# A change to a kernel

A Trainium2 kernel in raw Bass. Each change is traced through the code before it is run; then its result is given, and at the end why.

## The inputs

From the reference program:

~~~python
kernel_name = 'mk_early_fusion_d2_tok_img256_r4_e532ba'
~~~

The reference program's inputs, by name, type and shape:

~~~text
x: float32 [4, 64, 128, 64]
txt: float32 [4, 77, 64]
L0_tok_W: float32 [64, 1152]
L0_attn_Wq: float32 [64, 64]
L0_attn_bq: float32 [64]
L0_attn_Wk: float32 [64, 64]
L0_attn_bk: float32 [64]
L0_attn_Wv: float32 [64, 64]
L0_attn_bv: float32 [64]
L0_attn_Wg: float32 [64, 192]
L0_attn_bg: float32 [192]
L0_attn_input_bias: float32 [64]
L0_attn_norm_scale: float32 [64]
L0_ffn_Wr: float32 [64, 8]
L0_ffn_br: float32 [8]
L0_ffn_W1: float32 [8, 64, 64]
L0_ffn_b1: float32 [8, 64]
L0_ffn_g1: float32 [8, 64]
L0_ffn_be1: float32 [8, 64]
L0_ffn_m1: float32 [8, 64]
L0_ffn_v1: float32 [8, 64]
L0_ffn_W2: float32 [8, 64, 64]
L0_ffn_b2: float32 [8, 64]
L0_ffn_g2: float32 [8, 64]
L0_ffn_be2: float32 [8, 64]
L0_ffn_m2: float32 [8, 64]
L0_ffn_v2: float32 [8, 64]
L0_ffn_Wo: float32 [8, 64, 64]
L0_ffn_bo: float32 [8, 64]
L1_attn_W_in: float32 [256, 64]
L1_attn_conv_w: float32 [128, 4]
L1_attn_conv_b: float32 [128]
L1_attn_W_xproj: float32 [80, 128]
L1_attn_W_dt: float32 [128, 16]
L1_attn_b_dt: float32 [128]
L1_attn_A_log: float32 [128, 32]
L1_attn_D: float32 [128]
L1_attn_W_out: float32 [64, 128]
L1_attn_W_ff1: float32 [32, 64]
L1_attn_b_ff1: float32 [32]
L1_attn_W_ff2: float32 [64, 32]
L1_attn_b_ff2: float32 [64]
L1_ffn_attention_mask: float32 [8, 1, 1, 1024]
L1_ffn_wr: float32 [64, 1]
L1_ffn_br: float32 [1]
L1_ffn_w1: float32 [64, 256]
L1_ffn_b1: float32 [256]
L1_ffn_w2: float32 [256, 64]
L1_ffn_b2: float32 [64]
~~~

## The kernel

This version passes the check below. Parts that the changes do not touch are left out, as marked.

~~~python
import math
from contextlib import ExitStack
import numpy as np
import concourse.bass as bass
from concourse import mybir
F32 = mybir.dt.float32
BF16 = mybir.dt.bfloat16
ALU = mybir.AluOpType
ACT = mybir.ActivationFunctionType
AX_X = mybir.AxisListType.X
B, C, T, V = 4, 64, 128, 64
D = 64
PATCH, STRIDE, PAD = 16, 8, 8
NP_ = (T + PAD - PATCH) // STRIDE + 1
NF = PATCH // 2 + 1
assert PATCH == 2 * STRIDE and T == NP_ * STRIDE
RH = STRIDE // 2
TXT = 77
TOK = V * NP_
S = TOK + TXT
NPAIR = B // 2
L = 16
NC = -(-S // L)
SP = NC * L
NG = 3
G = SP // NG
CG = NC // NG
# ... lines 28 to 36 stand in the diff
NT = -(-S // 128)
LAST = S - 128 * (NT - 1)
# ... lines 39 to 54 stand in the diff
    for name, n in sizes:
        out[name] = (at, n)
        at += n
    return out, at
def build(nc, x, txt, wdft, wts, wexp, bn, out, dbg=None):
    lay, nw = places(WEIGHTS)
    elay, ne = places(EXPERTS)
    with ExitStack() as ctx:
        def sb(name, shape, dt=F32):
            return ctx.enter_context(nc.sbuf_tensor(name, shape, dt))
        sems = {}
        def s(name):
            if name not in sems:
                sems[name] = ctx.enter_context(nc.semaphore(name))
            return sems[name]
        PS = ctx.enter_context(nc.psum_tensor("PS", [128, 8, 512], F32))
        W_ = sb("weights", [128, nw])
        def w(name):
            a, n = lay[name]
            return W_[:, a:a + n]
        def col(name):
            a = lay["cols"][0] + COLS.index(name)
            return W_[:, a:a + 1]
        H = sb("hidden", [128, NPAIR, SP])
        pool_ = sb("pair_arrays", [128, 10, NPAIR, SP])
        P1, P2, P3, P4, P5, P6, P7, P8, P9, P10 = (pool_[:, i] for i in range(10))
        big = sb("big", [128, 2 * NPAIR * D * NC])
        Wt = sb("token_weights", [128, PATCH * 128])
# ... lines 83 to 90 stand in the diff
        aneg = sb("A_negative", [128, DS])
        wcol = sb("router_cols", [128, B, NT])
        one_bf = sb("ones_bf16", [128, 1], BF16)
        sel = sb("selected", [128, B * NT])
        lost = sb("later_beaten", [128, B * NT])
        ytmp = sb("y_rows", [128, 2, 4, D])
# ... lines 97 to 104 left out
        WV = [P4, P8]
# ... lines 106 to 116 left out
        INTER_BANKS = (4, 5, 0, 1, 2, 3)
# ... lines 118 to 133 left out
        wTb = P5[:, 1, 0:SP // 2].bitcast(BF16)
        wT = P5[:, 0, :]
        pick8 = big[:, ne:ne + E * 64].bitcast(BF16)
        tstart = [min(128 * j, SP - 128) for j in range(NT)]
# ... lines 138 to 165 stand in the diff
        RES = big[:, 0:B * NT * D].rearrange("p (b j d) -> p b j d", b=B, j=NT)
        beats = [big[:, 4096 + i * 640:4096 + i * 640 + SP // 2].bitcast(BF16) for i in range(3)]
        later = Wt[:, 0:SP]
        ROWS = [(128, [(b, 4 * i + j) for j in range(4)]) for b in range(B) for i in range(2)] + \
               [(LAST, [(b, NT - 1) for b in range(B)])]
        RANK_BANKS = (3, 6)
        RESID = [(p, j, nj, n) for p in range(NPAIR) for j, nj, n in ((0, 4, 128), (4, 4, 128), (NT - 1, 1, LAST))]
        groups = [(p, k) for p in range(NPAIR) for k in range(NG)]
        NGR = len(groups)
        def cols(k):
            return slice(k * G, (k + 1) * G)
        def half(b):
            return slice(64 * (b % 2), 64 * (b % 2) + 64)
        def block_pieces(b, h):
            b0, b1, b2 = TOK_BANKS[b]
# ... lines 181 to 183 left out
        def stepper(eng, name):
            n = [0]
            def step(ins):
                n[0] += 1
                ins.then_inc(s(name), 1)
                eng.wait_ge(s(name), n[0])
# ... lines 190 to 224 left out
            nc.vector.tensor_tensor(xc[:, p, cols(k)], xc[:, p, cols(k)], rs[:, p, cols(k)], ALU.mult).then_inc(s("ln_out"), 1)
# ... lines 226 to 279 left out
        def _(pe):
# ... lines 281 to 357 left out
                nc.tensor.transpose(PS[0:n, 6 + u % 2, 0:128], ve[:, p, t0:t0 + n], w("ident"))
                nc.tensor.transpose(PS[0:n, 6 + u % 2, 128:256], k_[:, p, t0:t0 + n], w("ident")).then_inc(s("rows_ps"), 1)
# ... lines 360 to 417 left out
                last = nc.tensor.transpose(PS[0:32, 5 + j // 4, (j % 4) * 128:(j % 4 + 1) * 128], parts[:, j, :], w("ident"))
# ... lines 419 to 430 left out
            def layer2(n):
# ... lines 432 to 434 left out
                for p in range(NPAIR):
                    last = nc.tensor.matmul(PS[:, 4 + p, 0:G], ew("E2", n % E), twin(h1b, n % 2)[:, p, :],
# ... lines 437 to 443 left out
            def layer3(n):
# ... lines 445 to 448 left out
                for p in range(NPAIR):
                    last = nc.tensor.matmul(PS[:, p, 0:G], ew("E3", e), twin(hwb, n % 2)[:, p, :],
                                            start=(e == 0), stop=False)
                    if e == E - 1:
                        pe.wait_ge(s("bias_weights"), 1)
                        last = nc.tensor.matmul(PS[:, p, 0:G], w("ebias"), wT[:, cols(k)], start=False, stop=True)
                last.then_inc(s("l3_ps"), 1)
# ... lines 456 to 464 left out
            layer3(NX - 1)
            def ready3(g):
                pe.wait_ge(s("ffn_out"), g % NG + 1)
# ... lines 468 to 547 stand in the diff
                    p, k = groups[g]
                    if g >= 2:
                        pe.wait_ge(s("mo_ev"), g - 1)
                    for b2 in range(2):
                        last = nc.tensor.matmul(PS[:, g % 2, 0:G], w("WoutT")[:, b2 * 128:(b2 + 1) * 128],
                                                batch_array(3, 2 * p + b2)[:, cols(k)], start=(b2 == 0), stop=(b2 == 1))
                    last.then_inc(s("mo_ps"), 1)
# ... lines 555 to 559 left out
                    nc.tensor.matmul(PS[:, 2 + (g - 1) % 2, 0:G], w("FF1"), P1[:, p, cols(k)],
                                     start=True, stop=True).then_inc(s("ff1_ps"), 1)
# ... lines 562 to 652 left out
        def _(act):
            step = stepper(act, "act_step")
            def f(o, i, fn, **kw):
                return nc.scalar.activation(o, i, fn, **kw)
# ... lines 657 to 745 left out
            for p in range(NPAIR):
                for i in range(IB):
                    c0, c1 = 1 + i * CB, min(1 + (i + 1) * CB, NC)
                    act.wait_ge(s("inter_ps"), p * IB + i + 1)
                    for b2 in range(2):
                        ins = f(WV[0][half(b2), p, c0 * L:c1 * L].rearrange("q (c r) -> q c r", r=L),
# ... lines 752 to 765 left out
            f(bns[:, :, :], bnw[:, 8:10, :], ACT.Sqrt, bias=EPS3).then_inc(s("bn_sd"), 1)
            act.wait_ge(s("logits"), 1)
            f(lg, lg, ACT.Exp).then_inc(s("gate_exp"), 1)
            act.wait_ge(s("bn_ready"), 1)
            act.wait_ge(s("ln_out"), 2 * NGR)
            def hidden1(n):
# ... lines 772 to 775 left out
                f(twin(h1b, n % 2), PS[:, 2:4, 0:G], ACT.Relu, bias=bnb[:, 0, e:e + 1],
                  scale=bns[:, 0, e:e + 1]).then_inc(s("h1_ev"), 1)
            def hidden2(n):
# ... lines 779 to 782 left out
                f(twin(h2b, n % 2), PS[:, 4:6, 0:G], ACT.Relu, bias=bnb[:, 1, e:e + 1],
                  scale=bns[:, 1, e:e + 1]).then_inc(s("h2_ev"), 1)
            hidden1(0)
            for n in range(NG * E):
                hidden2(n)
                if n + 1 < NG * E:
# ... lines 789 to 849 stand in the diff
                    act.wait_ge(s("mo_ps"), g + 1)
                    f(P1[:, p, cols(k)], PS[:, g % 2, 0:G], ACT.Copy).then_inc(s("mo_ev"), 1)
                if g >= 2:
                    p, k = groups[g - 2]
                    act.wait_ge(s("ff2_ps"), g - 1)
                    f(P4[:, p, cols(k)], PS[:, 4 + g % 2, 0:G], ACT.Sigmoid, bias=col("ff2b")).then_inc(s("ff2_ev"), 1)
            ln_act(act, 4, P1, P2, P3)
            def weight_columns(b):
                act.wait_ge(s("wcol_ps"), b + 1)
                f(wcol[:, b, 0:NT - 1], PS[:, 2, b * NT:b * NT + NT - 1], ACT.Copy)
                f(wcol[0:LAST, b, NT - 1:NT], PS[0:LAST, 2, b * NT + NT - 1:b * NT + NT], ACT.Copy).then_inc(s("wcol_ev"), 1)
            for b in range(B):
                for k in range(NG):
                    m = b * NG + k
                    act.wait_ge(s("wrow_ps"), m + 1)
                    f(wrow[b][:, cols(k)], PS[:, m % 2, 0:G], ACT.Identity, bias=col("br")).then_inc(s("wrow_ev"), 1)
# ... lines 866 to 868 left out
            def residual_part(i):
                pr, j0, nj, n = RESID[i]
                act.wait_ge(s("resid_ps"), i + 1)
                f(RES[0:n, 2 * pr:2 * pr + 2, j0:j0 + nj, :].rearrange("q b j d -> q j b d"),
                  PS[0:n, i % 2, 0:nj * 128].rearrange("q (j b d) -> q j b d", j=nj, b=2), ACT.Copy).then_inc(s("resid_ev"), 1)
            for b in range(B):
                for y in range(2 * NG):
                    m = b * 2 * NG + y
                    act.wait_ge(s("hid_ps"), m + 1)
                    f(hid[b][:, y // NG, cols(y % NG)], PS[:, 4 + m % 2, 0:G], ACT.Gelu_apprx_tanh,
                      bias=col("b1a" if y < NG else "b1b")).then_inc(s("hid_ready"), 1)
# ... lines 880 to 884 left out
        def _(pool):
# ... lines 886 to 913 left out
            for p in range(NPAIR):
                step(nc.gpsimd.memset((P8, P10)[p], 0.0))
                for b2 in range(2):
                    ins = nc.gpsimd.tensor_copy(qdiag[p][half(b2), :, b2], chunks(q_[half(b2), p, :]))
                ins.then_inc(s("qdiag_ready"), 1)
                pool.wait_ge(s("qdiag_ready"), p + 1)
            pool.wait_ge(s("states"), NPAIR)
            nc.gpsimd.tensor_copy(pick8.rearrange("p (e m) -> p e m", e=E),
                                  w("eyes8").unsqueeze(2).to_broadcast([128, E, 128])).then_inc(s("experts_zero"), 1)
            pool.wait_ge(s("gated"), NPAIR)
            pool.wait_ge(s("experts_zero"), 1)
# ... lines 925 to 957 stand in the diff
            nc.gpsimd.tensor_tensor(P4, H[:, :, :], P1, ALU.add).then_inc(s("residual"), 1)
        @block.vector
        def _(dve):
            step = stepper(dve, "dve_step")
# ... lines 962 to 969 stand in the diff
            nc.vector.memset(H[:, :, S:SP], 0.0).then_inc(s("txt_ev"), 1)
            dve.wait_ge(s("wtok_ps"), 1)
            for hh in range(2):
                for bank in range(-(-NOG // 4)):
                    o0 = bank * 4 * OG
# ... lines 975 to 978 left out
            def tokens_dve(b):
                dve.wait_ge(s("tok_shift"), b + 1)
                Hp = H[half(b), b // 2, 0:TOK].rearrange("q (v n) -> q n v", n=NP_)
                for bank, m, n, nm in block_pieces(b, b % 2):
                    ins = tt(Hp[:, n:n + nm], PS[half(b), bank, m * V:(m + nm) * V].rearrange("q (n v) -> q n v", v=V),
                             shifted[half(b), b // 2, n * V:(n + nm) * V].rearrange("q (n v) -> q n v", v=V), ALU.add)
                ins.then_inc(s("tokens"), 1)
# ... lines 986 to 988 left out
            ts(gbias[:, 0:1], gbias[:, 0:1], 0.1, None, ALU.mult).then_inc(s("gbias_ready"), 1)
# ... lines 990 to 1124 left out
            nc.vector.tensor_copy(wTb[0:32, SP - 128:SP], PS[0:32, 7, 0:128]).then_inc(s("gateT"), 1)
            dve.wait_ge(s("ln_out"), 2 * NGR)
            for n in range(NG * E + 1):
# ... lines 1128 to 1134 left out
                if n and n % E == 0:
                    k = n // E - 1
                    dve.wait_ge(s("l3_ps"), n)
                    tt(H[:, :, cols(k)], PS[:, 0:2, 0:G], H[:, :, cols(k)], ALU.add).then_inc(s("ffn_out"), 1)
            dve.wait_ge(s("ffn_out"), NG)
# ... lines 1140 to 1251 stand in the diff
                    p, k = groups[g - 1]
                    dve.wait_ge(s("ff1_ps"), g)
                    ts(P2[:, p, cols(k)], PS[:, 2 + (g - 1) % 2, 0:G], col("ff1b"), None,
                       ALU.add).then_inc(s("ff1_ev"), 1)
# ... lines 1256 to 1258 left out
                if g >= 2:
                    p, k = groups[g - 2]
                    dve.wait_ge(s("ff2_ev"), g - 1)
                    tt(H[:, p, cols(k)], H[:, p, cols(k)], P4[:, p, cols(k)], ALU.add).then_inc(s("mamba_out"), 1)
# ... lines 1263 to 1267 left out
            dve.wait_ge(s("ln_out"), 4 * NGR)
            dve.wait_ge(s("later_ready"), 1)
            sel3, lost3 = (a[:, :].rearrange("q (b j) -> q b j", b=B) for a in (sel, lost))
            def select(b):
                dve.wait_ge(s("rank_ps"), NT * (b + 1))
                dve.wait_ge(s("beats_ready"), NT * (b + 1))
                for a, n in ((slice(0, NT - 1), 128), (slice(NT - 1, NT), LAST)):
# ... lines 1275 to 1277 left out
                    last = tt(sv, sv, wcol[0:n, b, a], ALU.mult)
# ... lines 1279 to 1315 left out
def pack(inputs):
    f = {k: np.asarray(v) for k, v in inputs.items()}
    z = np.float32
    def diag2(a):
        o = np.zeros((2 * a.shape[0], 2 * a.shape[1]), z)
        o[:a.shape[0], :a.shape[1]] = a
        o[a.shape[0]:, a.shape[1]:] = a
        return o
    def twice(a):
        return np.concatenate([a, a], 0)
# ... lines 1326 to 1334 left out
    xp = f["L1_attn_W_xproj"]
    xB, xC = xp[DTR:DTR + DS].T, xp[DTR + DS:].T
    wout = np.zeros((128, 2, 2, 64), z)
    wr = np.zeros((2, 64, 2, 128), z)
    for i in range(2):
        wout[:, i, i, :] = f["L1_attn_W_out"].T
        wr[i, :, i, :] = f["L1_ffn_wr"]
    idx = np.arange(128)
    w2 = f["L1_ffn_w2"]
    parts = {
# ... lines 1345 to 1368 stand in the diff
    wexp = np.concatenate([diag2(f[f"L0_ffn_{n}"][e]) for n in ("W1", "W2", "Wo") for e in range(E)], 1)
    bn = np.concatenate([twice(f[f"L0_ffn_{n}"].T) for n in BN], 1)
    t, fr = np.arange(PATCH), np.arange(NF)
    ang = 2 * np.pi * np.outer(fr, t) / PATCH
    dft = (np.concatenate([np.cos(ang), -np.sin(ang)], 0) / np.sqrt(PATCH)).astype(z)
# ... lines 1374 to 1391 left out
~~~

## The check

Each version is built for the chip and then run in the instruction-level simulator with its race detector on. The run must end, and the outputs must be finite and agree with the reference within bounds. A version can fail by a data race, a semaphore race, a deadlock, NaN or inf, wrong values, a read of memory that it has not written, or a refusal by the build. The simulator fills memory that was never written with NaN and refuses most reads of bytes that still belong to an earlier tile.

## Change 1, to the kernel above

~~~diff
--- before.py
+++ after.py
@@ -28,9 +28,11 @@
 HC = 64 // L
 E = 8
 DI, DS, DTR, KC = 128, 32, 16, 4
-NPS = 4
-NS = DS // (2 * NPS)
 NSEG = B * NG
+NRING = 4
+DB = 32
+NQ = DB // (128 // DS)
+NSTEP = DI // (128 // DS) // 2
 HM = 32
 HF = 256
 KEEP = max(1, int(0.5 * S)) - 1
@@ -39,16 +41,17 @@
 LASTP = SP - 128 * (NT - 1)
 RMS_SCALE = 2.0 ** -30
 EDGE = 2.0 ** -7
+SQS = 3.0 ** -0.5
 assert G <= 512 and NC % NG == 0 and SP == NG * G
 OG = 7
 NOG = -(-D // OG)
 WEIGHTS = [("Wq", 128), ("Wk", 128), ("Wv", 128), ("Wi", 128), ("Wf", 128), ("Wo", 128), ("Wr", E), ("ebias", 128),
-           ("Win", 4 * DI), ("XB", 128), ("XC", 128), ("XD", 128), ("WdtT", DI), ("WoutT", 2 * 128), ("FF1", 128),
+           ("Win", 2 * DI), ("XB", 128), ("XC", 128), ("XD", 128), ("WdtT", DI), ("WoutT", 2 * 128), ("FF1", 128),
            ("FF2", 128), ("wr", 2 * 128), ("w1", 2 * HF), ("w2", 2 * D), ("ident", 128), ("ones", 128),
            ("cmask", HC), ("hmask", 2), ("eyes", DS), ("eyes8", E), ("after", 128), ("order", NT), ("b2row", D), ("brow", E), ("A_log", DS),
-           ("conv_w", KC), ("cols", 16)]
+           ("cwrow", KC * DI), ("ysel", NQ * DB), ("cols", 17)]
 EXPERTS = [("E1", E * 128), ("E2", E * 128), ("E3", E * 128)]
-COLS = ["bq", "bk", "bv", "bi", "bf", "bo", "ib", "ns", "br", "conv_b", "b_dt", "Dm", "ff1b", "ff2b", "b1a", "b1b"]
+COLS = ["bq", "bk", "bv", "bi", "bf", "bo", "ib", "ns", "br", "conv_b", "b_dt", "Dm", "ff1b", "ff2b", "b1a", "b1b", "b_dt_low"]
 BN = ["b1", "b2", "g1", "g2", "be1", "be2", "m1", "m2", "v1", "v2"]
 def places(sizes):
     at, out = 0, {}
@@ -83,8 +86,8 @@
         bnw = sb("bn_params", [128, len(BN), E])
         bns = sb("bn_scale", [128, 2, E])
         bnb = sb("bn_shift", [128, 2, E])
-        cst = sb("constants", [128, 6])
-        EPS5, EPS8, ONE, EPS3, HALF_LN, LN_EDGE = (cst[:, i:i + 1] for i in range(6))
+        cst = sb("constants", [128, 7])
+        EPS5, EPS8, ONE, EPS3, HALF_LN, LN_EDGE, SQB = (cst[:, i:i + 1] for i in range(7))
         gbias = sb("gate_bias", [128, 2])
         txt_sb = sb("txt_rows", [TXT, B * D])
         dend = sb("chunk_decay", [128, NPAIR, NC])
@@ -138,28 +141,31 @@
         def batch_array(i, b):
             return big[:, (4 * i + b) * SP:(4 * i + b + 1) * SP]
         assert 16 * SP <= 2 * NPAIR * D * NC
-        SBC = pool_[:, 3:5].rearrange("p s a t -> p s (a t)").bitcast(BF16)
-        def bc(b):
-            return SBC[:, :, b * SP:(b + 1) * SP]
-        pick = Wt[:, :].bitcast(BF16)
+        B4, C4 = (pool_[:, a:a + 2].rearrange("p s a t -> p (s a t)") for a in (1, 3))
+        def b4(seg):
+            return B4[:, (seg % B) * SP + (seg // B) * G:(seg % B) * SP + (seg // B + 1) * G]
+        def c4(seg):
+            return C4[:, (seg % B) * SP + (seg // B) * G:(seg % B) * SP + (seg // B + 1) * G]
+        pick = Wt[:, 0:NQ * 128]
+        win_tap = Wt[:, NQ * 128:NQ * 128 + KC * DI]
         diagD = sb("D_diagonal", [128, 128])
-        dlo_sb = sb("dt_low_rank", [128, 2, G])
-        xcp = [a.rearrange("p a t -> p (a t)") for a in (P6, P7)]
-        conv = [P8[:, i] for i in range(2)]
-        dlo = [dlo_sb[:, i, :] for i in range(2)]
-        resid = [P6, P7]
-        expo, frelu, logs = (P8, P9), (P1, P10), (P2, P3)
+        work = pool_[:, 5:9].rearrange("p s a t -> p (s a t)")
+        dlo = [pool_[:, 9].rearrange("p a t -> p (a t)")[:, i * 2 * G:(i + 1) * 2 * G].rearrange("p (b t) -> p b t", b=2) for i in range(2)]
+        def soft(i, k):
+            a = (i * 2 + k % 2 if i < 2 else 2 + i) * B * G
+            return work[:, a:a + B * G].rearrange("p (b t) -> p b t", b=B)
         def pair_of(i, p):
             return big[:, (4 * i + 2 * p) * SP:(4 * i + 2 * p + 2) * SP].rearrange("q (b t) -> q b t", b=2)
-        ring_mem = [pool_[:, a:b].rearrange("p s a t -> p (s a t)") for a, b in ((5, 9), (0, 3))]
-        def ring(mem, i):
-            n = 2 * NPS * G
-            return [ring_mem[mem][:, i * n:(i + 1) * n].rearrange("p (c h t) -> p c h t", c=NPS, h=2)[:, c] for c in range(NPS)]
-        hbuf, hcbuf, cbuf, decays, bx = ring(0, 0), ring(0, 1), ring(0, 2), ring(1, 0), ring(1, 1)
-        B_BANKS = (2, 6)
-        carry = sb("scan_carry", [128, DS])
+        def ring(i):
+            n = 2 * NRING * G
+            return [work[:, i * n:(i + 1) * n].rearrange("p (c h t) -> p c h t", c=NRING, h=2)[:, c] for c in range(NRING)]
+        hbuf, hcbuf, bx = ring(0), ring(1), ring(2)
+        carry = sb("scan_carry", [128, B * DS])
         def at(i, seg):
-            return big[:, 4 * i * SP + seg * G:4 * i * SP + (seg + 1) * G]
+            a = (4 * i + seg % B) * SP + (seg // B) * G
+            return big[:, a:a + G]
+        def at_k(i, k):
+            return big[:, 4 * i * SP:4 * (i + 1) * SP].rearrange("p (b t) -> p b t", b=B)[:, :, k * G:(k + 1) * G]
         TOK_BANKS = ((0, 1, 2), (3, 6, 7), (4, 5, 6), (7, 0, 1))
         wrow = [(P5, P6)[b // 2][:, b % 2] for b in range(B)]
         hid = [P7, P8, P9, P10]
@@ -468,80 +474,109 @@
                 if g == 0:
                     pe.wait_ge(s("ffn_out"), NG)
             ln_pe(pe, 3, ready3, P2)
-            pe.wait_ge(s("ln_out"), 3 * NGR)
-            for m in range(B * NG):
-                b, k = m // NG, m % NG
-                xin = P1[:, b // 2, cols(k)]
-                win = w("Win")[:, (b % 2) * 2 * DI:(b % 2 + 1) * 2 * DI]
-                if m >= 2:
-                    pe.wait_ge(s("xc_ev"), m - 1)
-                nc.tensor.matmul(PS[:, m % 2, 0:G], win[:, 0:DI], xin, start=True, stop=True).then_inc(s("xc_ps"), 1)
-                if m >= 2:
-                    pe.wait_ge(s("z_ev"), m - 1)
-                nc.tensor.matmul(PS[:, 2 + m % 2, 0:G], win[:, DI:2 * DI], xin,
-                                 start=True, stop=True).then_inc(s("z_ps"), 1)
-            pe.wait_ge(s("xc_ev"), B * NG)
-            pe.wait_ge(s("z_ev"), B * NG)
-            for m in range(B * NG + 1):
-                if m < B * NG:
-                    b, k = m // NG, m % NG
-                    u = batch_array(0, b)[:, cols(k)]
-                    pe.wait_ge(s("u_ready"), b + 1)
-                    if m >= 2:
-                        pe.wait_ge(s("bc_left"), m - 1)
-                        pe.wait_ge(s("dlo_ev"), m - 1)
-                    nc.tensor.matmul(PS[:, 4 + m % 2, 0:G], w("XD"), u, start=True, stop=True).then_inc(s("dlo_ps"), 1)
-                    nc.tensor.matmul(PS[:, 2 * (m % 2), 0:G], w("XB"), u, start=True, stop=True)
-                    nc.tensor.matmul(PS[:, 2 * (m % 2) + 1, 0:G], w("XC"), u, start=True, stop=True).then_inc(s("bc_ps"), 1)
-                if m >= 1:
-                    pe.wait_ge(s("dlo_ev"), m)
-                    if m >= 3:
-                        pe.wait_ge(s("dt_abs"), m - 2)
-                        pe.wait_ge(s("dt_relu"), m - 2)
-                    nc.tensor.matmul(PS[:, 6 + (m - 1) % 2, 0:G], w("WdtT"), dlo[(m - 1) % 2],
-                                     start=True, stop=True).then_inc(s("dt_ps"), 1)
+            pe.wait_ge(s("win_ready"), 1)
+            def in_proj(u):
+                k, p = u // NPAIR, u % NPAIR
+                bank = 4 * (u % 2)
+                pe.wait_ge(s("ln_out"), 2 * NGR + p * NG + k + 1)
+                pe.wait_ge(s("ln_ln"), 3 * NGR)
+                if u >= 2:
+                    pe.wait_ge(s("u_ready"), u - 1)
+                    pe.wait_ge(s("z_ev"), u - 1)
+                for j in reversed(range(KC)):
+                    back = KC - 1 - j
+                    skip = back if k == 0 else 0
+                    for b2 in range(2):
+                        last = nc.tensor.matmul(PS[:, bank + b2, skip:G], win_tap[64 * b2:64 * b2 + 64, j * DI:(j + 1) * DI],
+                                                P1[64 * b2:64 * b2 + 64, p, k * G + skip - back:(k + 1) * G - back],
+                                                start=(back == 0), stop=(j == 0))
+                last.then_inc(s("xc_ps"), 1)
+                for b2 in range(2):
+                    last = nc.tensor.matmul(PS[:, bank + 2 + b2, 0:G], w("Win")[64 * b2:64 * b2 + 64, DI:2 * DI],
+                                            P1[64 * b2:64 * b2 + 64, p, cols(k)], start=True, stop=True)
+                last.then_inc(s("z_ps"), 1)
+            def u_of(u, b2):
+                return batch_array(0, 2 * (u % NPAIR) + b2)[:, cols(u // NPAIR)]
+            def low_rank(u):
+                bank = 4 * (u % 2)
+                pe.wait_ge(s("u_ready"), min(u + 5, NPAIR * NG))
+                pe.wait_ge(s("z_ev"), min(u + 5, NPAIR * NG))
+                if u >= 2:
+                    pe.wait_ge(s("dt_abs"), u - 1)
+                    pe.wait_ge(s("dt_relu"), u - 1)
+                    pe.wait_ge(s("c_ev"), u - 1)
+                for b2 in range(2):
+                    last = nc.tensor.matmul(PS[:, bank + b2, 0:G], w("XD"), u_of(u, b2), start=True, stop=True)
+                last.then_inc(s("dlo_ps"), 1)
+                for b2 in range(2):
+                    last = nc.tensor.matmul(PS[:, bank + 2 + b2, 0:G], w("XB"), u_of(u, b2), start=True, stop=True)
+                last.then_inc(s("b_ps"), 1)
+            def steps_of(u):
+                bank = 4 * (u % 2)
+                pe.wait_ge(s("dlo_ev"), u + 1)
+                for b2 in range(2):
+                    last = nc.tensor.matmul(PS[:, bank + b2, 0:G], w("WdtT"), dlo[u % 2][:, b2, :], start=True, stop=True)
+                last.then_inc(s("dt_ps"), 1)
+                pe.wait_ge(s("b_ev"), u + 1)
+                for b2 in range(2):
+                    last = nc.tensor.matmul(PS[:, bank + 2 + b2, 0:G], w("XC"), u_of(u, b2), start=True, stop=True)
+                last.then_inc(s("c_ps"), 1)
+            for u in range(NPAIR * NG):
+                in_proj(u)
+            for u in range(NPAIR * NG):
+                low_rank(u)
+                if u:
+                    steps_of(u - 1)
+            steps_of(NPAIR * NG - 1)
             pe.wait_ge(s("pick_ready"), 1)
-            pe.wait_ge(s("bc_ready"), B)
-            pe.wait_ge(s("dt_abs"), B * NG)
-            pe.wait_ge(s("dt_relu"), B * NG)
+            pe.wait_ge(s("dt_abs"), NPAIR * NG)
+            pe.wait_ge(s("dt_relu"), NPAIR * NG)
+            pe.wait_ge(s("c_ev"), NPAIR * NG)
             pe.wait_ge(s("diag_ready"), 1)
-            def spread_pair(kind, seg, n, c):
-                bank = 4 if kind else B_BANKS[c % 2]
+            def spread_input(t):
+                seg, i = t // NSTEP, t % NSTEP
+                if i == 0:
+                    pe.wait_ge(s("dt_ready"), seg // B + 1)
+                if t:
+                    pe.wait_ge(s("b_used"), t)
                 for h in range(2):
-                    last = nc.tensor.matmul(PS[:, bank + h, 0:G], pick[:, bass.ds((n * (2 * NPS) + (2 * c + h)) * 128, 128)],
-                                            SBC[:, kind, seg * G:(seg + 1) * G], start=True, stop=True)
-                return last
-            def add_y(seg, n, c, h, stop):
-                if h == 0:
-                    pe.wait_ge(s("hc_ready"), n * NPS + (NPS * NS * seg + c + 1))
-                last = nc.tensor.matmul(PS[:, seg % 2, 0:G], w("ident"), hcbuf[c][:, h, :],
-                                        start=False, stop=stop, skip_group_check=True)
-                if h:
-                    last.then_inc(s("y_added"), 1)
-            def step_pe(seg, n, add):
-                first = seg == 0 and add is None
-                for c in range(NPS):
-                    if not (first and c < 2):
-                        pe.wait_ge(s("b_used"), n * NPS + (NPS * NS * seg + c - 1))
-                    spread_pair(0, seg, n, c).then_inc(s("b_spread"), 1)
-                    if add is not None:
-                        add_y(*add, c, 0, False)
-                    if not (first and c == 0):
-                        pe.wait_ge(s("c_copied"), n * NPS + (NPS * NS * seg + c))
-                    spread_pair(1, seg, n, c).then_inc(s("c_spread"), 1)
-                    if add is not None:
-                        add_y(*add, c, 1, add[0] < seg and c == NPS - 1)
-            for seg in range(NSEG):
-                step_pe(seg, 0, (seg - 1, NS - 1) if seg else None)
+                    r = DB * ((2 * (i % 2) + h + 2) % 4)
+                    last = nc.tensor.matmul(PS[:, 2 + h, 0:G], pick[r:r + DB, (i // 2) * 128:(i // 2 + 1) * 128],
+                                            at(2, seg)[r:r + DB], start=True, stop=True)
+                last.then_inc(s("x_spread"), 1)
+            def spread_step(t):
+                seg, i = t // NSTEP, t % NSTEP
+                if t >= 2:
+                    pe.wait_ge(s("scanned"), 2 * (t - 1))
+                for h in range(2):
+                    r = DB * (2 * (i % 2) + h)
+                    last = nc.tensor.matmul(PS[:, 4 + 2 * (t % 2) + h, 0:G], pick[r:r + DB, (i // 2) * 128:(i // 2 + 1) * 128],
+                                            at(1, seg)[r:r + DB], start=True, stop=True)
+                last.then_inc(s("dt_spread"), 1)
+            def start_y(seg):
                 if seg >= 2:
                     pe.wait_ge(s("ys_ready"), seg - 1)
                 nc.tensor.matmul(PS[:, seg % 2, 0:G], diagD[:, :], at(0, seg), start=True, stop=False,
                                  skip_group_check=True)
-                with pe.Fori(1, NS) as n:
-                    step_pe(seg, n, (seg, n - 1))
-            for c in range(NPS):
+            def add_y(t):
+                seg, i = t // NSTEP, t % NSTEP
+                if i == 0:
+                    start_y(seg)
+                pe.wait_ge(s("hc_ready"), t + 1)
                 for h in range(2):
-                    add_y(NSEG - 1, NS - 1, c, h, c == NPS - 1 and h == 1)
+                    r = DB * (2 * (i % 2) + h)
+                    last = nc.tensor.matmul(PS[r:r + DB, seg % 2, 0:G], w("ysel")[:, (i // 2) * DB:(i // 2 + 1) * DB],
+                                            hcbuf[t % NRING][:, h, :], start=False, stop=(i == NSTEP - 1 and h == 1),
+                                            skip_group_check=True)
+                last.then_inc(s("y_added"), 1)
+            for t in range(NSEG * NSTEP):
+                spread_input(t)
+                spread_step(t)
+                if t % 2 == 0 and t >= 4:
+                    add_y(t - 4)
+                    add_y(t - 3)
+            for t in range(NSEG * NSTEP - 4, NSEG * NSTEP):
+                add_y(t)
             pe.wait_ge(s("ys_ready"), NSEG)
             for g in range(NGR + 2):
                 if g < NGR:
@@ -789,61 +824,59 @@
                     hidden1(n + 1)
             f(aneg[:, :], w("A_log"), ACT.Exp).then_inc(s("a_exp"), 1)
             ln_act(act, 3, P1, P2, P3)
-            for b in range(B):
-                for k in range(NG):
-                    m = b * NG + k
-                    act.wait_ge(s("z_ps"), m + 1)
-                    f(batch_array(3, b)[:, cols(k)], PS[:, 2 + m % 2, 0:G], ACT.Silu).then_inc(s("z_ev"), 1)
-                act.wait_ge(s("conv_ready"), b + 1)
-                f(batch_array(0, b), conv[b % 2], ACT.Silu, bias=col("conv_b")).then_inc(s("u_ready"), 1)
-            def mid_part(b):
-                act.wait_ge(s("bc_left"), NG * (b + 1))
-                f(bc(b)[64:128], resid[b % 2][64:128], ACT.Copy).then_inc(s("bc_mid"), 1)
-            def logarithms(p):
-                act.wait_ge(s("dt_abs"), 2 * NG * (p + 1))
-                f(expo[p], expo[p], ACT.Exp, scale=-1.0).then_inc(s("dt_exp"), 1)
-                act.wait_ge(s("dt_exp"), p + 1)
-                f(logs[p], expo[p], ACT.Ln, bias=ONE).then_inc(s("dt_log"), 1)
-            for m in range(B * NG + 1):
-                if m < B * NG:
-                    b, k = m // NG, m % NG
-                    act.wait_ge(s("dlo_ps"), m + 1)
-                    if m >= 2:
-                        act.wait_ge(s("dt_ps"), m - 1)
-                    f(dlo[m % 2], PS[:, 4 + m % 2, 0:G], ACT.Copy).then_inc(s("dlo_ev"), 1)
-                    act.wait_ge(s("bc_ps"), m + 1)
-                    f(bc(b)[:, :, cols(k)], PS[:, 2 * (m % 2):2 * (m % 2) + 2, 0:G], ACT.Copy).then_inc(s("bc_high"), 1)
-                if m >= 1:
-                    b, k = (m - 1) // NG, (m - 1) % NG
-                    act.wait_ge(s("dt_ps"), m)
-                    f(expo[b // 2][:, b % 2, cols(k)], PS[:, 6 + (m - 1) % 2, 0:G], ACT.Abs,
-                      bias=col("b_dt")).then_inc(s("dt_abs"), 1)
-                if m >= NG and m % NG == 1:
-                    mid_part((m - 1) // NG - 1)
-                if m == 2 * NG:
-                    logarithms(0)
-            mid_part(B - 1)
-            logarithms(1)
+            def pair_cols(i, u):
+                return pair_of(i, u % NPAIR)[:, :, cols(u // NPAIR)]
+            for u in range(NPAIR * NG):
+                bank = 4 * (u % 2)
+                act.wait_ge(s("xc_ps"), u + 1)
+                f(pair_cols(0, u), PS[:, bank:bank + 2, 0:G], ACT.Silu, bias=col("conv_b")).then_inc(s("u_ready"), 1)
+                act.wait_ge(s("z_ps"), u + 1)
+                f(pair_cols(3, u), PS[:, bank + 2:bank + 4, 0:G], ACT.Silu).then_inc(s("z_ev"), 1)
+            def left(u):
+                bank = 4 * (u % 2)
+                act.wait_ge(s("dlo_ps"), u + 1)
+                if u >= 2:
+                    act.wait_ge(s("dt_ps"), u - 1)
+                f(dlo[u % 2], PS[:, bank:bank + 2, 0:G], ACT.Copy).then_inc(s("dlo_ev"), 1)
+                act.wait_ge(s("b_ps"), u + 1)
+                p, k = u % NPAIR, u // NPAIR
+                f(B4[:, 2 * p * SP:2 * (p + 1) * SP].rearrange("q (b t) -> q b t", b=2)[:, :, cols(k)],
+                  PS[:, bank + 2:bank + 4, 0:G], ACT.Copy).then_inc(s("b_ev"), 1)
+            def magnitude(u):
+                bank, p, k = 4 * (u % 2), u % NPAIR, u // NPAIR
+                act.wait_ge(s("dt_ps"), u + 1)
+                if k >= 2:
+                    act.wait_ge(s("dt_series"), k - 1)
+                f(soft(0, k)[:, 2 * p:2 * p + 2, :], PS[:, bank:bank + 2, 0:G], ACT.Abs, bias=col("b_dt")).then_inc(s("dt_abs"), 1)
+            def logarithms(k):
+                act.wait_ge(s("dt_abs"), NPAIR * (k + 1))
+                f(soft(0, k), soft(0, k), ACT.Exp, scale=-1.0).then_inc(s("dt_exp"), 1)
+                act.wait_ge(s("dt_exp"), k + 1)
+                if k:
+                    act.wait_ge(s("dt_large"), k)
+                f(soft(2, k), soft(0, k), ACT.Ln, bias=ONE).then_inc(s("dt_log"), 1)
+            def square(k):
+                act.wait_ge(s("dt_low"), k + 1)
+                act.wait_ge(s("dt_log"), k + 1)
+                f(soft(0, k), soft(3, k), ACT.Square, bias=SQB, scale=SQS).then_inc(s("dt_square"), 1)
+            for u in range(NPAIR * NG + 1):
+                if u < NPAIR * NG:
+                    left(u)
+                if u >= 1:
+                    magnitude(u - 1)
+                    if u % 2 == 0:
+                        logarithms(u // 2 - 1)
+                        square(u // 2 - 1)
+            def decay(t):
+                seg, i = t // NSTEP, t % NSTEP
+                act.wait_ge(s("dt_spread"), t + 1)
+                for h in range(2):
+                    g = (2 * (i % 2) + h) * NQ + i // 2
+                    bank = 4 + 2 * (t % 2) + h
+                    f(PS[:, bank, 0:G], PS[:, bank, 0:G], ACT.Exp, scale=aneg[:, g:g + 1]).then_inc(s("decay"), 1)
             act.wait_ge(s("a_ready"), 1)
-            act.wait_ge(s("dt_ready"), NPAIR)
-            act.wait_ge(s("bc_ready"), B)
-            def step_act(seg, n, first):
-                early = first and seg == 0
-                for c in range(NPS):
-                    for h in range(2):
-                        act.wait_ge(s("a_ready"), 1)
-                        if not early:
-                            act.wait_ge(s("scanned"), n * 2 * NPS + (2 * NPS * (NS * seg - 1) + 2 * c + h + 1))
-                        f(decays[c][:, h, :], at(1, seg), ACT.Exp,
-                          scale=aneg[:, bass.ds(n * (2 * NPS) + (2 * c + h), 1)]).then_inc(s("decay"), 1)
-                    if not early:
-                        act.wait_ge(s("hc_ready"), n * NPS + (NPS * (NS * seg - 1) + c + 1))
-                    act.wait_ge(s("c_spread"), n * NPS + (NPS * NS * seg + c + 1))
-                    f(cbuf[c], PS[:, 4:6, 0:G], ACT.Copy).then_inc(s("c_copied"), 1)
-            for seg in range(NSEG):
-                step_act(seg, 0, True)
-                with act.Fori(1, NS) as n:
-                    step_act(seg, n, False)
+            for t in range(NSEG * NSTEP):
+                decay(t)
             for g in range(NGR + 2):
                 if g < NGR:
                     p, k = groups[g]
@@ -925,33 +958,26 @@
             nc.gpsimd.memset(P5, 0.0).then_inc(s("experts_zero"), 1)
             pool.wait_ge(s("u_mm"), 4 * NT)
             pool.wait_ge(s("experts_zero"), 2)
-            nc.gpsimd.tensor_copy(pick.rearrange("p (e m) -> p e m", e=DS),
-                                  w("eyes").unsqueeze(2).to_broadcast([128, DS, 128])).then_inc(s("pick_ready"), 1)
+            nc.gpsimd.tensor_copy(pick.rearrange("p (e m) -> p e m", e=DB),
+                                  w("eyes").unsqueeze(2).to_broadcast([128, DB, DS])).then_inc(s("pick_ready"), 1)
+            nc.gpsimd.tensor_tensor(win_tap.rearrange("p (j e) -> p j e", j=KC), w("cwrow").rearrange("p (j e) -> p j e", j=KC),
+                                    w("Win")[:, 0:DI].unsqueeze(1).to_broadcast([128, KC, DI]), ALU.mult).then_inc(s("win_ready"), 1)
             pool.wait_ge(s("gateT"), 2)
             nc.gpsimd.tensor_copy(wT[0:32], wTb[0:32]).then_inc(s("bias_weights"), 1)
-            for p in range(NPAIR):
-                pool.wait_ge(s("series"), p + 1)
-                nc.gpsimd.tensor_tensor(pair_of(1, p), pair_of(1, p), pair_of(2, p), ALU.mult).then_inc(s("series_mid"), 1)
-                pool.wait_ge(s("dt_sum"), p + 1)
-                bs = slice(0, 2 - p)
-                nc.gpsimd.tensor_tensor(pair_of(2, p)[:, bs], pair_of(1, p)[:, bs], pair_of(0, p)[:, bs],
-                                        ALU.mult).then_inc(s("dt_ready"), 1)
-            def step_pool(seg, n, first):
-                early = first and seg == 0
-                for c in range(NPS):
-                    pool.wait_ge(s("scanned"), n * 2 * NPS + (2 * NPS * NS * seg + 2 * c + 2))
-                    if seg % NG < NG - 1:
-                        nc.gpsimd.tensor_copy(carry[:, bass.ds(n * (2 * NPS) + 2 * c, 2)], hbuf[c][:, :, G - 1]).then_inc(s("carried"), 1)
-                    pool.wait_ge(s("c_copied"), n * NPS + (NPS * NS * seg + c + 1))
-                    if not early:
-                        pool.wait_ge(s("y_added"), n * NPS + (NPS * (NS * seg - 1) + c + 1))
-                    nc.gpsimd.tensor_tensor(hcbuf[c], hbuf[c], cbuf[c], ALU.mult).then_inc(s("hc_ready"), 1)
-            for seg in range(NSEG):
-                step_pool(seg, 0, True)
-                with pool.Fori(1, NS) as n:
-                    step_pool(seg, n, False)
-            pool.wait_ge(s("b_spread"), NPS * NS * NSEG)
-            pool.wait_ge(s("c_spread"), NPS * NS * NSEG)
+            def output_term(t):
+                seg, i = t // NSTEP, t % NSTEP
+                pool.wait_ge(s("scanned"), 2 * (t + 1))
+                if seg // B < NG - 1:
+                    a = (seg % B) * DS + 2 * i
+                    nc.gpsimd.tensor_copy(carry[:, a:a + 2], hbuf[t % NRING][:, :, G - 1]).then_inc(s("carried"), 1)
+                if t >= NRING:
+                    pool.wait_ge(s("y_added"), t - NRING + 1)
+                nc.gpsimd.tensor_tensor(hcbuf[t % NRING], hbuf[t % NRING], c4(seg).unsqueeze(1).to_broadcast([128, 2, G]),
+                                        ALU.mult).then_inc(s("hc_ready"), 1)
+            for t in range(NSEG * NSTEP):
+                output_term(t)
+            pool.wait_ge(s("x_spread"), NSTEP * NSEG)
+            pool.wait_ge(s("dt_spread"), NSTEP * NSEG)
             nc.gpsimd.memset(later[:, 128:SP], 1.0)
             nc.gpsimd.tensor_copy(later[:, 0:128], w("after")).then_inc(s("later_ready"), 1)
             pool.wait_ge(s("ln_out"), 4 * NGR)
@@ -962,8 +988,8 @@
             tt = nc.vector.tensor_tensor
             stt = nc.vector.scalar_tensor_tensor
             ts = nc.vector.tensor_scalar
-            for c_, v in zip((EPS5, EPS8, ONE, HALF_LN, LN_EDGE),
-                             (1e-5, 1e-8 * RMS_SCALE, 1.0, 0.5 * math.log(RMS_SCALE), -math.log1p(EDGE))):
+            for c_, v in zip((EPS5, EPS8, ONE, HALF_LN, LN_EDGE, SQB),
+                             (1e-5, 1e-8 * RMS_SCALE, 1.0, 0.5 * math.log(RMS_SCALE), -math.log1p(EDGE), -0.75 * SQS)):
                 nc.vector.memset(c_, v)
             nc.vector.memset(one_bf[:, :], 1.0)
             nc.vector.memset(EPS3, 1e-3).then_inc(s("const_ready"), 1)
@@ -1140,112 +1166,71 @@
             ln_dve(dve, 3, P1, P3)
             dve.wait_ge(s("a_exp"), 1)
             ts(aneg[:, :], aneg[:, :], -1.0, None, ALU.mult).then_inc(s("a_ready"), 1)
-            dve.wait_ge(s("ln_out"), 3 * NGR)
             ts(diagD[:, :], w("ident"), col("Dm"), None, ALU.mult).then_inc(s("diag_ready"), 1)
-            for i in range(2):
-                step(nc.vector.memset(xcp[i][:, 0:KC - 1], 0.0))
-            for b in range(B):
-                xp = xcp[b % 2]
-                for k in range(NG):
-                    m = b * NG + k
-                    dve.wait_ge(s("xc_ps"), m + 1)
-                    nc.vector.tensor_copy(xp[:, KC - 1 + k * G:KC - 1 + (k + 1) * G], PS[:, m % 2, 0:G]).then_inc(s("xc_ev"), 1)
-                dve.wait_ge(s("xc_ev"), NG * (b + 1))
-                if b >= 2:
-                    dve.wait_ge(s("u_ready"), b - 1)
-                cw = w("conv_w")
-                step(ts(conv[b % 2], xp[:, 0:SP], cw[:, 0:1], None, ALU.mult))
-                for j in range(1, KC):
-                    ins = stt(conv[b % 2], xp[:, j:j + SP], cw[:, j:j + 1], conv[b % 2], ALU.mult, ALU.add)
-                    if j < KC - 1:
-                        step(ins)
-                ins.then_inc(s("conv_ready"), 1)
-            dve.wait_ge(s("z_ps"), B * NG)
-            dve.wait_ge(s("u_ready"), B)
-            def softplus(p, part):
-                dt, low = pair_of(1, p), pair_of(2, p)
-                if part == 0:
-                    dve.wait_ge(s("dt_exp"), p + 1)
-                    step(ts(low, expo[p], EDGE, None, ALU.min))
-                    ts(dt, low, 1.0 / 3.0, -0.5, ALU.mult, ALU.add).then_inc(s("series"), 1)
-                    if p:
-                        low_part(B - 1)
-                    dve.wait_ge(s("dt_log"), p + 1)
-                    step(ts(logs[p], logs[p], -math.log1p(EDGE), 0.0, ALU.add, ALU.max))
-                    tt(frelu[p], frelu[p], logs[p], ALU.add).then_inc(s("dt_large"), 1)
-                else:
-                    dve.wait_ge(s("series_mid"), p + 1)
-                    step(stt(dt, dt, 1.0, low, ALU.add, ALU.mult))
-                    dve.wait_ge(s("dt_large"), p + 1)
-                    tt(dt, dt, frelu[p], ALU.add).then_inc(s("dt_sum"), 1)
-                    if p:
-                        dve.wait_ge(s("dt_sum"), p + 1)
-                        tt(low[:, 1], dt[:, 1], pair_of(0, p)[:, 1], ALU.mult).then_inc(s("dt_u_last"), 1)
-            def low_part(b):
-                dve.wait_ge(s("bc_mid"), b + 1)
-                tt(bc(b)[96:128], resid[b % 2][96:128], bc(b)[96:128], ALU.subtract).then_inc(s("bc_ready"), 1)
-            for m in range(B * NG + 1):
-                if m < B * NG:
-                    b, k = m // NG, m % NG
-                    if b >= 2 and k == 0:
-                        dve.wait_ge(s("bc_ready"), b - 1)
-                    dve.wait_ge(s("bc_high"), m + 1)
-                    tt(resid[b % 2][:, :, cols(k)], PS[:, 2 * (m % 2):2 * (m % 2) + 2, 0:G], bc(b)[:, :, cols(k)],
-                       ALU.subtract).then_inc(s("bc_left"), 1)
-                if m >= 1:
-                    b, k = (m - 1) // NG, (m - 1) % NG
-                    dve.wait_ge(s("dt_abs"), m)
-                    ts(frelu[b // 2][:, b % 2, cols(k)], PS[:, 6 + (m - 1) % 2, 0:G], col("b_dt"), 0.0,
-                       ALU.add, ALU.max).then_inc(s("dt_relu"), 1)
-                if m >= NG + 2 and m % NG == 2:
-                    low_part(m // NG - 1)
-                if m == 2 * NG + 2:
-                    softplus(0, 0)
-                if m == 3 * NG + 2:
-                    softplus(0, 1)
-            softplus(1, 0)
-            softplus(1, 1)
-            dve.wait_ge(s("bc_ready"), B)
-            dve.wait_ge(s("dt_ready"), NPAIR)
-            dve.wait_ge(s("dt_u_last"), 1)
-            def input_term(seg, n, c, early):
-                if not early:
-                    dve.wait_ge(s("scanned"), n * 2 * NPS + (2 * NPS * (NS * seg - 1) + 2 * c + 2))
-                dve.wait_ge(s("b_spread"), n * NPS + (NPS * NS * seg + c + 1))
-                bank = B_BANKS[c % 2]
-                tt(bx[c], at(2, seg).unsqueeze(1).to_broadcast([128, 2, G]), PS[:, bank:bank + 2, 0:G],
-                   ALU.mult).then_inc(s("b_used"), 1)
-            def scan_pair(seg, n, c, early):
-                b, k = seg // NG, seg % NG
-                dve.wait_ge(s("b_used"), n * NPS + (NPS * NS * seg + c + 1))
-                if not early:
-                    dve.wait_ge(s("hc_ready"), n * NPS + (NPS * (NS * seg - 1) + c + 1))
-                if k:
-                    dve.wait_ge(s("carried"), n * NPS + (NPS * NS * ((NG - 1) * b + k - 1) + c + 1))
+            def evacuate(u):
+                bank, p, k = 4 * (u % 2), u % NPAIR, u // NPAIR
+                dve.wait_ge(s("dt_ps"), u + 1)
+                dve.wait_ge(s("dt_abs"), u + 1)
+                if k >= 2:
+                    dve.wait_ge(s("dt_large"), k - 1)
+                ts(soft(1, k)[:, 2 * p:2 * p + 2, :], PS[:, bank:bank + 2, 0:G], col("b_dt_low"), -math.log1p(EDGE),
+                   ALU.add, ALU.max).then_inc(s("dt_relu"), 1)
+                dve.wait_ge(s("c_ps"), u + 1)
+                nc.vector.tensor_copy(C4[:, 2 * p * SP:2 * (p + 1) * SP].rearrange("q (b t) -> q b t", b=2)[:, :, cols(k)],
+                                      PS[:, bank + 2:bank + 4, 0:G]).then_inc(s("c_ev"), 1)
+            def softplus(k):
+                low, dt, large = soft(3, k), at_k(1, k), soft(2, k)
+                dve.wait_ge(s("dt_exp"), k + 1)
+                ts(low, soft(0, k), EDGE, None, ALU.min).then_inc(s("dt_low"), 1)
+                dve.wait_ge(s("dt_log"), k + 1)
+                dve.wait_ge(s("dt_relu"), NPAIR * (k + 1))
+                stt(large, large, math.log1p(EDGE), soft(1, k), ALU.max, ALU.add).then_inc(s("dt_large"), 1)
+                dve.wait_ge(s("dt_square"), k + 1)
+                stt(dt, soft(0, k), 0.8125, low, ALU.add, ALU.mult).then_inc(s("dt_series"), 1)
+                dve.wait_ge(s("dt_series"), k + 1)
+                dve.wait_ge(s("dt_large"), k + 1)
+                step(tt(dt, dt, large, ALU.add))
                 for h in range(2):
-                    dve.wait_ge(s("decay"), n * 2 * NPS + (2 * NPS * NS * seg + 2 * c + h + 1))
-                    nc.vector.tensor_tensor_scan(hbuf[c][:, h, :], decays[c][:, h, :], bx[c][:, h, :],
-                                                 carry[:, bass.ds(n * (2 * NPS) + (2 * c + h), 1)] if k else 0.0, ALU.mult,
-                                                 ALU.add).then_inc(s("scanned"), 1)
-            def step_dve(seg, n, before, number=None):
-                early = number == 0 and seg == 0
-                for c in range(NPS):
-                    input_term(seg, n, c, early)
-                    if c:
-                        scan_pair(seg, n, c - 1, early)
-                    elif before is not None:
-                        scan_pair(*before, NPS - 1, number == 1 and seg == 0)
+                    ins = tt(at_k(2, k)[64 * (1 - h):64 * (1 - h) + 64], dt[64 * h:64 * h + 64], at_k(0, k)[64 * h:64 * h + 64],
+                             ALU.mult)
+                ins.then_inc(s("dt_ready"), 1)
+            step(ts(col("b_dt_low"), col("b_dt"), -math.log1p(EDGE), None, ALU.add))
+            for u in range(NPAIR * NG):
+                evacuate(u)
+                if u % 2:
+                    softplus(u // 2)
+            dve.wait_ge(s("dt_ready"), NG)
+            dve.wait_ge(s("b_ev"), NPAIR * NG)
+            def input_term(t):
+                seg = t // NSTEP
+                dve.wait_ge(s("x_spread"), t + 1)
+                tt(bx[t % NRING], b4(seg).unsqueeze(1).to_broadcast([128, 2, G]), PS[:, 2:4, 0:G], ALU.mult).then_inc(s("b_used"), 1)
+            def scan_half(t, h):
+                seg, i = t // NSTEP, t % NSTEP
+                b, k = seg % B, seg // B
+                if h == 0:
+                    dve.wait_ge(s("b_used"), t + 1)
+                    if t >= NRING:
+                        dve.wait_ge(s("hc_ready"), t - NRING + 1)
+                    if k:
+                        dve.wait_ge(s("carried"), t - B * NSTEP + 1)
+                dve.wait_ge(s("decay"), 2 * t + h + 1)
+                a = b * DS + 2 * i + h
+                nc.vector.tensor_tensor_scan(hbuf[t % NRING][:, h, :], PS[:, 4 + 2 * (t % 2) + h, 0:G], bx[t % NRING][:, h, :],
+                                             carry[:, a:a + 1] if k else 0.0, ALU.mult, ALU.add).then_inc(s("scanned"), 1)
             def finish_y(seg):
-                dve.wait_ge(s("y_added"), NPS * NS * (seg + 1))
+                dve.wait_ge(s("y_added"), NSTEP * (seg + 1))
                 tt(at(3, seg), at(3, seg), PS[:, seg % 2, 0:G], ALU.mult).then_inc(s("ys_ready"), 1)
-            for seg in range(NSEG):
-                step_dve(seg, 0, (seg - 1, NS - 1) if seg else None, 0)
-                step_dve(seg, 1, (seg, 0), 1)
-                if seg:
-                    finish_y(seg - 1)
-                with dve.Fori(2, NS) as n:
-                    step_dve(seg, n, (seg, n - 1))
-            scan_pair(NSEG - 1, NS - 1, NPS - 1, False)
+            for t in range(NSEG * NSTEP):
+                if t:
+                    scan_half(t - 1, 0)
+                input_term(t)
+                if t:
+                    scan_half(t - 1, 1)
+                if t % NSTEP == 6 and t >= NSTEP:
+                    finish_y(t // NSTEP - 1)
+            for h in range(2):
+                scan_half(NSEG * NSTEP - 1, h)
             finish_y(NSEG - 1)
             for g in range(NGR + 2):
                 if 1 <= g <= NGR:
@@ -1345,24 +1330,26 @@
         "Wq": diag2(f["L0_attn_Wq"]), "Wk": diag2(f["L0_attn_Wk"]), "Wv": diag2(f["L0_attn_Wv"]),
         "Wi": diag2(wg[:, 0:D]), "Wf": diag2(wg[:, D:2 * D]), "Wo": diag2(wg[:, 2 * D:]),
         "Wr": twice(f["L0_ffn_Wr"]), "ebias": rows(np.tile(f["L0_ffn_bo"], (3, 2))),
-        "Win": diag2(f["L1_attn_W_in"].T), "XB": np.concatenate([xB] * 4, 1), "XC": np.concatenate([xC] * 4, 1),
+        "Win": twice(f["L1_attn_W_in"].T), "XB": np.concatenate([xB] * 4, 1), "XC": np.concatenate([xC] * 4, 1),
         "XD": wide(xp[0:DTR].T), "WdtT": rows(f["L1_attn_W_dt"].T), "WoutT": wout.reshape(128, 256),
         "FF1": wide(diag2(f["L1_attn_W_ff1"].T)), "FF2": rows(diag2(f["L1_attn_W_ff2"].T)),
         "wr": wr.reshape(128, 256), "w1": diag2(f["L1_ffn_w1"]), "w2": np.concatenate([w2[0:128], w2[128:]], 1),
         "ident": np.eye(128, dtype=z), "ones": diag2(np.ones((64, 64), z)),
         "cmask": (idx[:, None] // L % HC == np.arange(HC)[None]).astype(z),
         "hmask": (idx[:, None] // 64 == np.arange(2)[None]).astype(z),
-        "eyes": np.concatenate([np.eye(DS, dtype=z) * (i != 1) for i in range(4)], 0),
+        "eyes": np.concatenate([np.eye(DB, dtype=z)] * 4, 0),
         "eyes8": ((idx[:, None] % E == np.arange(E)[None]) & (idx[:, None] < 3 * E)).astype(z),
         "after": (idx[None] > idx[:, None]).astype(z),
         "order": (KEEP - (S - 1 - (idx[:, None] + 128 * np.arange(NT)[None]))).astype(z),
         "b2row": np.tile(f["L1_ffn_b2"], (128, 1)), "brow": np.tile(f["L0_ffn_br"], (128, 1)),
-        "A_log": f["L1_attn_A_log"], "conv_w": f["L1_attn_conv_w"],
+        "A_log": f["L1_attn_A_log"].reshape(DI // 4, 4, DS).transpose(1, 2, 0).reshape(128, DI // 4),
+        "cwrow": np.tile(f["L1_attn_conv_w"].T.reshape(1, KC * DI), (128, 1)),
+        "ysel": (4 * np.arange(NQ)[None, :, None] + (idx // DS)[:, None, None] == np.arange(DB)[None, None, :]).astype(z).reshape(128, NQ * DB),
     }
     two = {"bq": f["L0_attn_bq"], "bk": f["L0_attn_bk"], "bv": f["L0_attn_bv"], "bi": bg[0:D], "bf": bg[D:2 * D],
            "bo": bg[2 * D:], "ib": f["L0_attn_input_bias"], "ns": f["L0_attn_norm_scale"],
            "ff1b": f["L1_attn_b_ff1"], "ff2b": f["L1_attn_b_ff2"], "br": np.tile(f["L1_ffn_br"], 64)}
-    one = {"conv_b": f["L1_attn_conv_b"], "b_dt": f["L1_attn_b_dt"], "Dm": f["L1_attn_D"],
+    one = {"conv_b": f["L1_attn_conv_b"], "b_dt": f["L1_attn_b_dt"], "b_dt_low": f["L1_attn_b_dt"], "Dm": f["L1_attn_D"],
            "b1a": f["L1_ffn_b1"][0:128], "b1b": f["L1_ffn_b1"][128:]}
     parts["cols"] = np.concatenate([column(np.concatenate([two[n]] * 2) if n in two else one[n]) for n in COLS], 1)
     wts = np.concatenate([parts[n] for n, _ in WEIGHTS], 1)
~~~

### Trace

1. The hunks, in order.
 - Constants: NPS and NS go. NRING=4, DB=32, NQ=8 and NSTEP=16 come in, beside G=368, SP=1104, NSEG=12. SQS is added.
 - Weights: Win shrinks to 256 columns, conv_w goes, cwrow (512), ysel (256) and a 17th column b_dt_low come in. cst grows to 7.
 - Buffers: B4 over P2,P3; C4 over P4,P5; `work` over P6..P9; dlo in P10; pick and win_tap in Wt; carry [128,128]; dlo_sb removed.
 - PE: in_proj, low_rank, steps_of, then spread_input (banks 2,3), spread_step (banks 4..7), add_y (banks 0,1).
 - ACT: Silu, left, magnitude, logarithms, square, decay in PSUM.
 - Pool: pick, win_tap, output_term.
 - DVE: SQB, evacuate, softplus, input_term, scan_half, finish_y.
 - pack: new layouts of Win, eyes, A_log, cwrow, ysel.

2. Sizes. WEIGHTS changes by -256-4+512+256+1=509 words, 2036 bytes. carry adds 384 bytes, cst 4, and dlo_sb frees 2944, so the total falls. `work` holds 4*2208=8832 words: six soft slots of 1472 fill it exactly, and so do three rings of 2944. dlo needs 1472 of P10's 2208. pick and win_tap end at 1536 of Wt's 2048. No bound is passed.

3. Index algebra. pick column `e*32+m` holds `eyes[p,e]`, one where p%32==e. The slice at q=i//2 sends channel r+4q+e' to partitions 32e'+m. A_log becomes [32e'+n, d//4], and decay takes g=(2*(i%2)+h)*8+i//2, which is r/4+q. ysel puts partition group e' into column 4q+e', back to row r+4q+e'. XB and XC repeat four times, matching 32e'+n. In softplus the u*dt product is written with halves exchanged, and spread_input reads row (2*(i%2)+h+2)%4, which undoes the exchange. The algebra agrees.

4. The convolution. Tap j=3 has back=0 and starts the bank. For k=0, back=3 writes columns 3..368 and reads 0..365. For k=1 it reads 365..733, whose first three columns belong to group k=0 of the same p, covered by the cumulative `ln_out` wait. Zero padding is right. The two 64-row halves write different banks, so the row-tile warning about one shared bank is met.

5. The softplus formula. Square gives (low-0.75)²/3; adding 0.8125 gives low²/3-low/2+1, times low: the log1p series. max(log,c) plus max(x+b-c,-c) is relu plus max(log-c,0). Correct. SQB is set before const_ready, and b_dt_low is rewritten under `step` before evacuate reads it.

6. In-projection banks. u=2 reuses banks 0..3 after u_ready>=1 and z_ev>=1. low_rank(0) waits for 5 of each (u=0,2,4 done), low_rank(1) for 6. `ln_ln` is incremented in a part left out, so that count cannot be checked. B4's first write is in P2 (u=0); its first write in P3, at u=1, follows in_proj(5) and so ln_out>=18.

7. Is there a deadlock in low_rank, left and softplus? low_rank(2) needs dt_abs, dt_relu and c_ev at 1; these need steps_of(0), issued before it. logarithms(0) and square(0) need dt_low 1, from DVE after evacuate(1), which needs steps_of(1), issued after low_rank(2). PE waits for nothing later than evacuate(u-2). No cycle appears.

8. Reuse of soft slots. soft(0,2) is soft(0,0): magnitude(4) waits dt_series>=1, after the last read. soft(1,2): evacuate(4) waits dt_large>=1, after the read by stt. soft(3) is read by ACT's square; the DVE rewrite follows dt_square. These close.

9. soft(2) is one slot for every k. ACT writes it by `f(soft(2, k), soft(0, k), ACT.Ln, bias=ONE)` after `act.wait_ge(s("dt_large"), k)`. DVE's stt updates it in place and increments dt_large, but `step(tt(dt, dt, large, ALU.add))` reads it once more afterwards. Does anything order that read before the next Ln?
 For k=1: before logarithms(1), ACT runs magnitude(3), waiting dt_ps 4. steps_of(3) follows low_rank(4), which waits dt_relu>=3, from evacuate(2). On DVE evacuate(2) follows softplus(0), whose tt is awaited by `step`. Ordered.

10. For k=2: the read is the tt of softplus(1), DVE order evacuate(3), softplus(1), evacuate(4). The Ln follows left(5), magnitude(4), magnitude(5) and Exp(2). left(5) waits dlo_ps 6 and b_ps 6; low_rank(5) waits dt_relu>=4 and c_ev>=4, both from evacuate(3), before softplus(1). magnitude(4) and (5) wait dt_ps 5 and 6; steps_of(4) and steps_of(5) wait only dlo_ev and b_ev, incremented by ACT. dt_series>=1 is from softplus(0). square(1) waits dt_low 2, ahead of the tt. Finally dt_large>=2 is incremented by the stt ahead of the tt. There is no low_rank(6) to carry a later DVE count. No wait of ACT or PE implies that the tt for k=1 has read `large`. The Trainium skill's overview says engines are independent and unsynchronised access is a hazard. The Ln usually comes microseconds later, but nothing orders it.

11. Scan loop. spread_step(t) waits scanned 2(t-1), so scan t-2 has left its bank. bx slot t%4: x_spread(t) follows spread_step(t-1), hence scan t-3. hbuf waits hc_ready t-3, so output_term(t-4) is over. carry at k waits carried t-63, the exact count for step t-64. hcbuf waits y_added t-3. These hold.

12. Accumulation and the end. start_y(2) waits ys_ready 1; finish_y(0) runs at t=22, after PE added steps 14 and 15 at t=18, while start_y(2) stands at t=36. Each start matmul covers the whole bank width and all quadrants, so later adds accumulate. The last pairs are 186,187 in the loop and 188..191 after it. `later` waits for both spreads at 192.

13. Weighing. Arithmetic, sizes, banks and ring counts agree. The fault standing is the unordered write-after-read on soft(2) between ACT's Ln for k=2 and DVE's tt for k=1. It rests on printed waits alone, and a detector that follows ordering meets it whatever the timing; one that judged only actual overlap could miss it. The forecast is a data race.

Verdict before the run: it fails with a data race (chance of passing: 34 in 100).

### Result

The version failed with a data race.

~~~text
RaceCondition: Single-core race (core 0)
WRITE(pair_arrays) without proper synchronization with prior op READ(pair_arrays) which is DVE instruction #332, but this WRITE is only synchronized with DVE instructions through #330.
Prior Instruction I-6756 : DVE TensorTensor wait:S[dt_large]>=2 out=[dt.float32@big_set+4784:[[17664, 128], [1104, 4], [1, 368]]] in=[dt.float32@big_set+4784:[[17664, 128], [1104, 4], [1, 368]], dt.float32@pair_arrays_set+16928:[[22080, 128], [1, 1472]]] op=AluOpType.add  update:S[dve_step]++1
Current Instruction I-4410 : ACT Activation wait:S[dt_large]>=2 out=[dt.float32@pair_arrays_set+16928:[[22080, 128], [1, 1472]]] in=[dt.float32@pair_arrays_set+11040:[[22080, 128], [1, 1472]], dt.float32@constants_set+2:[[7, 128], [1, 1]], 1, 0] func=ActivationFunctionType.Ln  update:S[dt_log]++1
~~~

## Trying a fix

Step 10 found this fault. DVE #332 (I-6756) is softplus(1)'s `tt(dt, dt, large, ALU.add)`, reading `large` at +16928; I-4410 is the Ln for k=2, writing there. Its `dt_large`>=2 reaches only DVE #330, the stt. The Ln needs `dt_ready`, incremented after that tt.

~~~diff
--- before.py
+++ after.py
@@ -854,5 +854,5 @@
                 act.wait_ge(s("dt_exp"), k + 1)
                 if k:
-                    act.wait_ge(s("dt_large"), k)
+                    act.wait_ge(s("dt_ready"), k)
                 f(soft(2, k), soft(0, k), ACT.Ln, bias=ONE).then_inc(s("dt_log"), 1)
             def square(k):
~~~

`dt_ready` reaches k only after softplus(k-1) has stepped past its tt, so the Ln follows every read of `large`, and the stt too. No cycle appears: softplus(k-1) needs dt_square k, from square(k-1), which ACT issues before logarithms(k), and evacuations whose inputs are already issued. No space or increment changes. The remaining risk is a later race or a numerical fault in the rewritten scan, or at a meeting with left-out lines, that the first fault hid. Chance of passing: 80 in 100.

The patched version passed the check.

The run confirms that with `dt_ready` at k before the Ln, no further fault appears in the check (the patched version was not run on a chip). The fault is cured with more order than needed: `ins.then_inc(s("dt_ready"), 1)` stands on the last of two products issued after the add, so the Ln also waits for them. Order after the add alone, whose completion `step` already counts on `dve_step`, would suffice.

## Why change 1 failed

The rule that decides the case, from the Trainium skill's overview and the message: engines are independent, so a slot's rewrite on another engine must be ordered after its last read, by a wait on that reader or by a chain of waits that starts at it, at a later compute instruction of its engine or at a drain after it. `dt_large` tells that `large` is filled, not that it has been consumed. Before the change, `logs` gave each pair its own array, P2 or P3, so no later Ln of `logarithms` rewrote one. The hazard exists on a chip too; whether the Ln would overtake the add depends on timing (not run).

The trace in hindsight. The forecast was right. Step 10 decided it: neither the waits of ACT nor those of PE cover the k=1 add, and the message names exactly that pair. One detail of step 7 is false: `logarithms(0)` does not need `dt_low`. It waits `dt_abs` at 2 and its own `dt_exp` at 1, and DVE raises `dt_low` only after that `dt_exp`. Only `square(0)` waits `dt_low` at 1, so the conclusion that no cycle appears stands. A detail of step 12 is false too: the start matmul of `start_y` writes columns `0:G`, 368 of the bank's 512, not the whole bank width. The later adds write only columns within `0:G`, so they accumulate as the step concludes. Step 9's ordering for k=1 holds, through `low_rank(4)` and evacuate(2). Step 10's "usually comes microseconds later" is a guess that nothing printed measures. Step 6 left the `ln_ln` count open because its increments are left out; the patched version has the same wait and passed, so the result settles it for the simulator. Step 13's doubt about a detector that looks only at overlap is settled: the message speaks of synchronisation, not overlap.

To carry over. When a single buffer serves every trip of a loop across two engines, check that the writer's waits, directly or through other engines, reach back to a semaphore incremented by the last reader, by a later compute instruction of its engine or by a drain after it, and not only to the instruction that filled the buffer, and trace the last trip, where waits of a later trip no longer cover it.
